# A change to a kernel

A Trainium2 kernel in Tile for eight cores. Each change is traced through the code before it is run; then its result is given, and at the end why.

## The inputs

From the reference program:

~~~python
kernel_name = 'mk_macaron_d1_jaxref_r8_068b1b'
_drawn_inputs = setup_float32
def setup_float32(seed: int=0):
    np.random.seed(seed)
    _w = jnp.asarray
    def _L0_attn_setup():
        import jax, jax.numpy as jnp
        import numpy as np
        HEADS = 16
        PHI = (1.0 + np.sqrt(5.0)) / 2.0
        def phi_bias(L):
            pos = jnp.arange(L, dtype=jnp.float32) * PHI % 1.0
            dist = jnp.abs(pos[:, None] - pos[None, :])
            return jnp.log(jnp.exp(-dist) + 1e-08)
        key = jax.random.key(0)
        k1, k2, k3, k4 = jax.random.split(key, 4)
        B, L, D = (2, 256, 128)
        x = jax.random.normal(k1, (B, L, D), dtype=jnp.float32)
        w_qkv = jax.random.normal(k2, (D, 3 * D), dtype=jnp.float32) * D ** (-0.5)
        w_proj = jax.random.normal(k3, (D, D), dtype=jnp.float32) * D ** (-0.5)
        b_proj = jax.random.normal(k4, (D,), dtype=jnp.float32) * 0.01
        return {'x': x, 'w_qkv': w_qkv, 'w_proj': w_proj, 'b_proj': b_proj}
    _L0_attn_in = _L0_attn_setup()
    def _L0_ffn_setup():
        import jax, jax.numpy as jnp
        import numpy as np
        DIM = 128
        HIDDEN = 512
        E = 8
        B, S = (2, 512)
        key = jax.random.key(0)
        ks = jax.random.split(key, 8)
        sd = 1.0 / np.sqrt(DIM)
        sh = 1.0 / np.sqrt(HIDDEN)
        return {'x': jax.random.normal(ks[0], (B, S, DIM), dtype=jnp.float32), 'router_w': jax.random.uniform(ks[1], (DIM, E), jnp.float32, -sd, sd), 'router_b': jax.random.uniform(ks[2], (E,), jnp.float32, -sd, sd), 'w1': jax.random.uniform(ks[3], (E, DIM, 2 * HIDDEN), jnp.float32, -sd, sd), 'b1': jax.random.uniform(ks[4], (E, 2 * HIDDEN), jnp.float32, -sd, sd), 'w2': jax.random.uniform(ks[5], (E, HIDDEN, DIM), jnp.float32, -sh, sh), 'b2': jax.random.uniform(ks[6], (E, DIM), jnp.float32, -sh, sh)}
    _L0_ffn_in = _L0_ffn_setup()
    _d = {'L0_attn_x': _L0_attn_in['x'], 'L0_attn_w_qkv': _L0_attn_in['w_qkv'], 'L0_attn_w_proj': _L0_attn_in['w_proj'], 'L0_attn_b_proj': _L0_attn_in['b_proj'], 'L0_ffn_router_w': _L0_ffn_in['router_w'], 'L0_ffn_router_b': _L0_ffn_in['router_b'], 'L0_ffn_w1': _L0_ffn_in['w1'], 'L0_ffn_b1': _L0_ffn_in['b1'], 'L0_ffn_w2': _L0_ffn_in['w2'], 'L0_ffn_b2': _L0_ffn_in['b2']}
    _x0 = _d['L0_attn_x']
    _d['L0_attn_x'] = jax.random.normal(jax.random.fold_in(jax.random.key(0), 1), (4, 1024, 128), dtype=_x0.dtype)
    del _x0
    return _d
def setup_float32(seed=0):
    import zlib
    import numpy as np
    out = dict(_drawn_inputs(seed))
    spreads = {}
    factors = {'L0_attn_b_proj': 3.85, 'L0_ffn_b1': 3.219}
    for name, (base, spread) in spreads.items():
        noise = np.random.default_rng([zlib.crc32(name.encode()), seed]).standard_normal(out[name].shape)
        drawn = base * np.exp(spread * noise) if base else spread * noise
        out[name] = jnp.asarray(drawn.astype(out[name].dtype))
    for name, factor in factors.items():
        out[name] = (out[name] * factor).astype(out[name].dtype)
    return out
def setup_inputs():
    return {k: jnp.asarray(v).astype(jnp.bfloat16) for k, v in setup_float32(0).items()}
~~~

## The kernel

This version passes the check below.

~~~python
from contextlib import nullcontext
import numpy as np
import ml_dtypes
import concourse.bass as bass
import concourse.tile as tile
from concourse import mybir
from concourse.replica_groups import get_cc_xor_peer_info
BF = mybir.dt.bfloat16
F16 = mybir.dt.float16
F32 = mybir.dt.float32
I32 = mybir.dt.int32
AF = mybir.ActivationFunctionType
ALU = mybir.AluOpType
AX = mybir.AxisListType
ET = mybir.EngineType
H, DH, D, L, E, HID = 16, 8, 128, 1024, 8, 512
SCALE = DH ** -0.5
EPS = 1e-5
SAFE = 75.0
CAP = 64
G8 = [list(range(8))]
def input_shard_spec():
    return {"L0_attn_x": ("core_a", ("core_b", "hbm"), None)}
def _tables():
    phi = np.float32((1.0 + np.sqrt(5.0)) / 2.0)
    pos = (np.arange(L, dtype=np.float32) * phi) % np.float32(1.0)
    w = np.exp(-np.abs(pos[:, None] - pos[None, :])) + np.float32(1e-8)
    p = np.arange(128)
    tok = [np.concatenate([256 * q + 2 * p + f for f in range(2)]) for q in range(4)]
    mult = np.zeros((4, 128, 8, 256), np.float32)
    qrow = np.zeros((4, 2, 128, 1024), np.float32)
    for q in range(4):
        k = np.concatenate([tok[q ^ j] for j in range(4)])
        for kt in range(8):
            mult[q, :, kt, :] = w[np.ix_(k[128 * kt:128 * kt + 128], tok[q])]
        for f in range(2):
            qrow[q, f] = np.log(w[np.ix_(256 * q + 2 * p + f, k)]) / np.float32(SCALE)
    return mult.reshape(4, 128, 2048).astype(ml_dtypes.bfloat16), qrow
def kernel(tc: tile.TileContext, ins: dict, outs: list) -> None:
    nc = tc.nc
    x_in, out = ins["L0_attn_x"], outs[0]
    rw_in, rb_in = ins["L0_ffn_router_w"], ins["L0_ffn_router_b"]
    w1_in, b1_in, w2_in, b2_in = ins["L0_ffn_w1"], ins["L0_ffn_b1"], ins["L0_ffn_w2"], ins["L0_ffn_b2"]
    wqkv_in, wp_in, bp_in = ins["L0_attn_w_qkv"], ins["L0_attn_w_proj"], ins["L0_attn_b_proj"]
    bf16 = ml_dtypes.bfloat16
    mult_np, qrow_np = _tables()
    hd = np.arange(128)
    misc = np.zeros((128, 185), np.float32)
    misc[:, 0:8] = np.arange(8)
    misc[:, 8] = (hd % 32) == 8
    misc[:, 9:25] = (hd[:, None] // 8) == np.arange(16)[None, :]
    misc[:, 25:153] = (hd[:, None] // 8) == (hd[None, :] // 8)
    misc[:, 153:161] = CAP * np.arange(8)
    misc[:, 161:165] = hd[:, None] + 128 * np.arange(4)[None, :]
    misc[:, 181:185] = (hd[:, None] // 32) == np.arange(4)[None, :]
    consts = np.zeros((128, 920), np.float32)
    consts[:, 0:128] = np.eye(128)
    consts[:, 128:256] = hd[:, None] < hd[None, :]
    consts[0:8, 256:768] = np.arange(512)[None, :] // CAP == np.arange(8)[:, None]
    consts[0:2, 768:896] = np.arange(128)[None, :] // CAP == np.arange(2)[:, None]
    consts[0, 896:912] = CAP * (np.arange(16) % 8)
    consts_d = nc.inline_tensor(consts.astype(bf16), name="consts_d")
    iota_d = nc.inline_tensor(np.tile(np.arange(512, dtype=np.float16), (128, 1)), name="iota_d")
    misc_d = nc.inline_tensor(misc, name="misc_d")
    mult_d = nc.inline_tensor(mult_np, name="mult_d")
    qrow_d = nc.inline_tensor(qrow_np, name="qrow_d")
    quarter = nc.sync.partition_id() % 4
    with (
        tc.sbuf_pool(name="const", bufs=1) as cp,
        tc.sbuf_pool(name="work", bufs=3) as wk,
        tc.sbuf_pool(name="two", bufs=2) as wk2,
        tc.sbuf_pool(name="slow", bufs=1) as sp1,
        tc.sbuf_pool(name="pbp", bufs=8) as ppool,
        tc.psum_pool(name="pbig", bufs=2) as pbig,
        tc.psum_pool(name="pav", bufs=1) as pav,
        tc.psum_pool(name="pmm", bufs=3) as pmm,
    ):
        x_sb = [cp.tile([128, 2, 128], BF, name=f"x_sb{c}") for c in range(2)]
        for c in range(2):
            nc.sync.dma_start(x_sb[c][:], x_in[c, :, :].rearrange("(p f) d -> p f d", f=2))
        con = cp.tile([128, 920], BF, name="con")
        nc.scalar.dma_start(con[:], consts_d[:, :])
        identb, upper, e8, e2 = con[:, 0:128], con[:, 128:256], con[:, 256:768], con[0:2, 768:896]
        baser = con[0:1, 896:920]
        rwb = cp.tile([128, 8], BF, name="rwb")
        nc.scalar.dma_start(rwb[:], rw_in[:, :])
        rbb = cp.tile([128, 8], BF, name="rbb")
        nc.scalar.dma_start(rbb[:], rb_in[:].unsqueeze(0).to_broadcast([128, 8]))
        misc_sb = cp.tile([128, 185], F32, name="misc_sb")
        nc.scalar.dma_start(misc_sb[:], misc_d[:, :])
        iota8, onecol, hsel, blk = misc_sb[:, 0:8], misc_sb[:, 8:9], misc_sb[:, 9:25], misc_sb[:, 25:153]
        base8, pcol, quad = misc_sb[:, 153:161], misc_sb[:, 161:165], misc_sb[:, 181:185]
        iota = cp.tile([128, 512], F16, name="iota")
        nc.scalar.dma_start(iota[:], iota_d[:, :])
        wqkv_sb = cp.tile([128, 384], BF, name="wqkv_sb")
        nc.scalar.dma_start(wqkv_sb[:], wqkv_in[:, :])
        b1_sb = cp.tile([128, 1024], BF, name="b1_sb")
        wz = cp.tile([128, 512], BF, name="wz")
        ones = cp.tile([128, 128], BF, name="ones")
        nc.vector.memset(ones[:], 1.0)
        nc.vector.memset(wz[:], 0.0)
        nc.vector.memset(b1_sb[:], 0.0)
        nc.scalar.dma_start(b1_sb[0:8, :], b1_in[:, :])
        b2_sb = cp.tile([8, 128], BF, name="b2_sb")
        nc.scalar.dma_start(b2_sb[:], b2_in[:, :])
        b2p = cp.tile([2, 512], BF, name="b2p")
        nc.scalar.dma_start(b2p[:].rearrange("j (s d) -> j s d", s=4), b2_in[:, :].rearrange("(s j) d -> j s d", j=2))
        w1_sb = [cp.tile([128, 2, 1024], BF, name=f"w1_sb{i}") for i in range(4)]
        for i in range(4):
            nc.sync.dma_start(w1_sb[i][:], w1_in[2 * i:2 * i + 2, :, :].rearrange("e d f -> d e f"))
        w2_sb = [cp.tile([128, 8, 128], BF, name=f"w2_sb{i}") for i in range(4)]
        for i in range(4):
            nc.sync.dma_start(w2_sb[i][:], w2_in[:, i * 128:(i + 1) * 128, :].rearrange("e p d -> p e d"))
        wp_sb = cp.tile([128, 128], BF, name="wp_sb")
        nc.sync.dma_start(wp_sb[:], wp_in[:, :])
        bpb = cp.tile([128, 128], BF, name="bpb")
        nc.sync.dma_start(bpb[:], bp_in[:].unsqueeze(0).to_broadcast([128, 128]))
        wmul = cp.tile([128, 8, 256], BF, name="wmul")
        nc.sync.dma_start(wmul[:].rearrange("p k q -> p (k q)"),
                          mult_d[bass.ds(quarter, 1), :, :].rearrange("o p k -> (o p) k"))
        negh = cp.tile([128, 2], F32, name="negh")
        nc.vector.memset(negh[:], -0.5)
        zer = cp.tile([1, 512], BF, name="zer")
        nc.vector.memset(zer[:], 0.0)
        wq_pad = cp.tile([128, 2, 16, 32], BF, name="wq_pad")
        nc.vector.memset(wq_pad[:], 0.0)
        v_sb = [cp.tile([128, 8, 16, 9], BF, name=f"v_sb{c}") for c in range(2)]
        fin = [cp.tile([128, 8, 256], BF, name=f"fin{c}") for c in range(2)]
        for c in range(2):
            nc.vector.memset(v_sb[c][:, :, :, 8:9], 1.0)
        identf = cp.tile([128, 128], F32, name="identf")
        nc.vector.tensor_copy(identf[:], identb)
        rwf = cp.tile([128, 8], F32, name="rwf")
        nc.vector.tensor_copy(rwf[:], rwb[:])
        prw = pmm.tile([128, 512], F32, name="prw", tag="mm")
        nc.tensor.matmul(prw[:, 0:8], lhsT=ones[:], rhs=rwb[:], start=True, stop=True)
        rwc = cp.tile([128, 8], F32, name="rwc")
        nc.vector.scalar_tensor_tensor(rwc[:], prw[:, 0:8], -1.0 / D, rwf[:], ALU.mult, ALU.add)
        b2x = cp.tile([8, 128], BF, name="b2x")
        b2y = cp.tile([2, 512], BF, name="b2y")
        flag = cp.tile([128, 1], I32, name="flag")
        wide = [False]
        def bank(tag):
            t = pmm.tile([128, 512], F32, name=tag, tag="mm")
            return t[:, :]
        def pair(tag, big):
            if not (big and wide[0]):
                return bank("pg" + tag), bank("pa" + tag)
            t = pbig.tile([128, 1024], F32, name="ph" + tag, tag="big")
            return t[:, 0:512], t[:, 512:1024]
        def set_wide(on):
            wide[0] = on
        def copy(act, o, i):
            return nc.scalar.copy(o, i) if act else nc.vector.tensor_copy(o, i)
        def warm(n):
            if aux:
                for _ in range(n):
                    nc.tensor.matmul(aux[0][:, 256:512], lhsT=ones[:], rhs=wz[:, 0:256], start=True, stop=True)
        aux = []
        def set_warm(on):
            aux[:] = [pav.tile([128, 512], F32, name="aux", tag="av")] if on else []
        def after(ins):
            return tc.issue_after(ins.ins) if ins is not None else nullcontext()
        def padding(r):
            nc.scalar.activation(b2y[:], b2p[:], AF.Copy, scale=2.0)
            nc.scalar.activation(b2x[:], b2_sb[:], AF.Copy, scale=2.0)
            with after(lastpow[0]):
                nc.gpsimd.tensor_copy(wq_pad[:, :, :, 0:8],
                                      wqkv_sb[:, 0:256].rearrange("p (s h d) -> p s h d", s=2, h=16))
        def bound():
            gp = aux[0]
            with after(ra["mc"]):
                for s_ in range(2):
                    ws = wqkv_sb[:, 128 * s_:128 * s_ + 128]
                    nc.tensor.matmul(gp[:, 128 * s_:128 * s_ + 128], lhsT=ws, rhs=ws, start=True, stop=True)
            gr = cp.tile([128, 2, 128], F32, name="gr")
            nc.scalar.copy(gr[:].rearrange("p s k -> p (s k)"), gp[:, 0:256])
            gm = cp.tile([128, 2, 128], F32, name="gm")
            nc.gpsimd.tensor_tensor(gm[:], gr[:], blk.unsqueeze(1).to_broadcast([128, 2, 128]), ALU.mult)
            yield
            cur = (gm[:, 1, :], gm[:, 0, :])
            big = cp.tile([128, 2], F32, name="bigb")
            for lv in range(3):
                nc.tensor.matmul(gp[:, 0:128], lhsT=cur[1], rhs=cur[0], start=True, stop=True)
                nc.tensor.matmul(gp[:, 128:256], lhsT=cur[0], rhs=cur[1], start=True, stop=True)
                nx = cp.tile([128, 256], F32, name=f"gx{lv}")
                nc.scalar.copy(nx[:], gp[:, 0:256])
                yield
                if lv == 1:
                    nr, nx = nx, cp.tile([128, 256], F32, name="gxc")
                    nc.gpsimd.tensor_scalar(nx[:], nr[:], 1e4, -1e4, ALU.min, ALU.max)
                    ab = cp.tile([128, 128], F32, name="gab")
                    nc.gpsimd.tensor_tensor(ab[:], nx[:, 0:128], nx[:, 0:128], ALU.mult)
                    nc.vector.tensor_reduce(big[:, 0:1], ab[:], AX.X, ALU.max)
                    yield
                cur = (nx[:, 0:128], nx[:, 128:256])
            tr = cp.tile([128, 128], F32, name="gtr")
            nc.gpsimd.tensor_tensor(tr[:], cur[0], cur[1], ALU.mult)
            gs = cp.tile([128, 1], F32, name="gs")
            nc.vector.tensor_reduce(gs[:], tr[:], AX.X, ALU.add)
            yield
            nc.tensor.matmul(gp[:, 0:16], lhsT=gs[:].to_broadcast([128, 128]), rhs=hsel, start=True, stop=True)
            nc.tensor.matmul(gp[:, 128:256], lhsT=big[:, 0:1].to_broadcast([128, 128]), rhs=identf[:],
                             start=True, stop=True)
            fm = cp.tile([128, 2], F32, name="gfm")
            nc.vector.tensor_reduce(fm[:, 0:1], gp[:, 0:16], AX.X, ALU.max)
            nc.vector.tensor_reduce(fm[:, 1:2], gp[:, 128:256], AX.X, ALU.max)
            ok = cp.tile([128, 2], F32, name="gok")
            nc.vector.tensor_scalar(ok[:, 0:1], fm[:, 0:1], (SAFE / (1.01 * 128 * SCALE)) ** 16, None, ALU.is_le)
            nc.vector.tensor_scalar(ok[:, 1:2], fm[:, 1:2], 1e6, None, ALU.is_le)
            safe = cp.tile([128, 1], F32, name="safe")
            nc.vector.tensor_tensor(safe[:], ok[:, 0:1], ok[:, 1:2], ALU.mult)
            nc.vector.tensor_scalar(flag[:], safe[:], 0.5, None, ALU.is_lt)
            yield
        def load_flag(t, engines):
            return nc.values_load(t[0:1, 0:1], engines=engines, min_val=0, max_val=1,
                                  skip_runtime_bounds_check_because="the flag is the result of a comparison")
        lastpow = [None]
        lastmm = [None]
        def ln_stats(xv, tag, first=None):
            st = wk.tile([128, 2, 6], F32, name="st_" + tag, tag="st")
            mv = wk.tile([128, 2, 2], F32, name="mv_" + tag, tag="mv")
            with after(first):
                for i in range(2):
                    nc.vector.bn_stats(st[:, i, :], xv[:, i, :])
            for i in range(2):
                nc.vector.bn_aggr(mv[:, i, :], st[:, i, :])
            ve = wk.tile([128, 2], F32, name="ve_" + tag, tag="ve")
            nc.vector.tensor_scalar(ve[:], mv[:, :, 1], EPS, None, ALU.add)
            rs = wk.tile([128, 2], F32, name="rs_" + tag, tag="rs")
            lastpow[0] = nc.gpsimd.tensor_tensor(rs[:], ve[:], negh[:], ALU.pow)
            return mv, rs
        def turn(xv, tag, act):
            pt = pmm.tile([128, 1024], BF, name=f"pt_{tag}", tag="mm")
            for i in range(2):
                nc.tensor.transpose(pt[:, i * 128:(i + 1) * 128], xv[:, i, :], identb)
            xT = wk.tile([128, 256], F32, name=f"xT_{tag}", tag="xT")
            copy(act, xT[:], pt[:, 0:256])
            return xT
        def route(xv, turned, tag, r, lone):
            mv, rs = ln_stats(xv, tag, r.get("first"))
            xnb = wk.tile([128, 2, 128], BF, name=f"xnb_{tag}", tag="xnb")
            def normed(eng):
                for i in range(2):
                    r["cb"] = eng.tensor_scalar(xnb[:, i, :], xv[:, i, :], mv[:, i, 0:1], rs[:, i:i + 1],
                                                ALU.subtract, ALU.mult)
            if not lone:
                normed(nc.gpsimd)
            xT = turned()
            pl = bank(f"pl_{tag}")
            for i in range(2):
                ml = nc.tensor.matmul(pl[:, 8 * i:8 * i + 8], lhsT=xT[:, i * 128:(i + 1) * 128], rhs=rwc[:],
                                      start=True, stop=True)
            if lone:
                with after(ml):
                    warm(lone)
            yield
            lg = wk.tile([128, 2, 8], F32, name=f"lg_{tag}", tag="lg")
            for i in range(2):
                nc.vector.scalar_tensor_tensor(lg[:, i, :], pl[:, 8 * i:8 * i + 8], rs[:, i:i + 1], rbb[:],
                                               ALU.mult, ALU.add)
            yield
            mx = wk.tile([128, 2, 8], F32, name=f"mx_{tag}", tag="mx")
            ix = wk.tile([128, 2, 8], mybir.dt.uint32, name=f"ix_{tag}", tag="ix")
            for i in range(2):
                nc.vector.max(mx[:, i, :], lg[:, i, :])
            for i in range(2):
                nc.vector.max_index(ix[:, i, :], mx[:, i, :], lg[:, i, :])
            mk = wk.tile([128, 2, 8], F32, name=f"mk_{tag}", tag="mk")
            mkb = wk.tile([128, 2, 8], BF, name=f"mkb_{tag}", tag="mkb")
            for t in (mkb, mk):
                mo = nc.vector.tensor_tensor(t[:], iota8.unsqueeze(1).to_broadcast([128, 2, 8]),
                                        ix[:, :, 0:1].to_broadcast([128, 2, 8]), ALU.is_equal)
            if lone:
                with after(mo):
                    normed(nc.vector)
            yield
            pc = bank(f"pc_{tag}")
            nc.tensor.matmul(pc[:, 0:24], lhsT=ones[0:1, :], rhs=baser, start=True, stop=False, skip_group_check=True)
            for lo, w, i in ((0, upper, 0), (8, upper, 1), (8, ones[:], 0), (16, ones[:], 0), (16, ones[:], 1)):
                r["mc"] = nc.tensor.matmul(pc[:, lo:lo + 8], lhsT=w, rhs=mkb[:, i, :], start=False, stop=True,
                                           skip_group_check=True)
            if lone:
                with after(r["mc"]):
                    warm(4)
            pm = wk.tile([128, 2, 8], F32, name=f"pm_{tag}", tag="pm")
            nc.vector.tensor_tensor(pm[:], pc[:, 0:16].rearrange("p (n e) -> p n e", e=8), mk[:], ALU.mult)
            slot = wk.tile([128, 2], F32, name=f"slot_{tag}", tag="slot")
            nc.vector.tensor_reduce(slot[:], pm[:], AX.X, ALU.add)
            yield
            pp = wk.tile([128, 2, 512], BF, name=f"pp_{tag}", tag="pp")
            for i in range(2):
                nc.vector.tensor_scalar(pp[:, i, :], iota[:], slot[:, i:i + 1], None, ALU.is_equal)
            cm = wk.tile([128, 1], F32, name=f"cm_{tag}", tag="cm")
            nc.vector.tensor_reduce(cm[:], pc[:, 16:24], AX.X, ALU.max)
            ov = cp.tile([128, 1], I32, name=f"ov_{tag}")
            nc.vector.tensor_scalar(ov[:], cm[:], CAP + 0.5, None, ALU.is_gt)
            r.update(xnb=xnb, mk=mk, slot=slot, pp=pp, ov=ov)
            yield
        def ffn(r, xv, dst, tag, act):
            px = bank(f"px_{tag}")
            for i in range(2):
                nc.tensor.matmul(px, lhsT=r["xnb"][:, i, :], rhs=r["pp"][:, i, :], start=i == 0, stop=i == 1)
            xs = wk2.tile([128, 512], BF, name=f"xs_{tag}", tag="xs")
            copy(act, xs[:], px)
            yield
            pT = wk2.tile([128, 4, 256], BF, name=f"pT_{tag}", tag="pT")
            uT = wk2.tile([128, 4, 512], BF, name=f"uT_{tag}", tag="uT")
            yield
            for hc in range(4):
                if hc == 1:
                    sr = bank(f"sr_{tag}")
                    with after(mh):
                        for i in range(2):
                            nc.tensor.matmul(sr[:, 128 * i:128 * i + 128],
                                             lhsT=r["slot"][:, i:i + 1].to_broadcast([128, 128]), rhs=identf[:],
                                             start=True, stop=True)
                    srs = wk2.tile([128, 256], F16, name=f"srs_{tag}", tag="srs")
                    nc.vector.tensor_copy(srs[:], sr[:, 0:256])
                pg, pa = pair(f"_{tag}{hc}", hc != 2)
                for s_ in (1, 0):
                    cs = slice(512 * s_ + 128 * hc, 512 * s_ + 128 * hc + 128)
                    ph = pg if s_ else pa
                    nc.tensor.matmul(ph, lhsT=b1_sb[:, cs], rhs=e8, start=True, stop=True)
                    for e in range(8):
                        mh = nc.tensor.matmul(ph[:, CAP * e:CAP * e + CAP], lhsT=w1_sb[e // 2][:, e % 2, cs],
                                         rhs=xs[:, CAP * e:CAP * e + CAP], start=False, stop=True,
                                         skip_group_check=True)
                        if e == 3:
                            yield
                    if s_:
                        th = wk.tile([128, 512], BF, name=f"th_{tag}{hc}", tag="th")
                        nc.scalar.activation(th[:], pg, AF.Tanh, scale=0.5)
                    else:
                        nc.vector.scalar_tensor_tensor(uT[:, hc, :], th[:], 1.0, pa, ALU.add, ALU.mult)
                        for s2 in ((), (0, 1), (2,), (3,))[hc]:
                            nc.vector.tensor_scalar(pT[:, s2, :], srs[:], pcol[:, s2:s2 + 1], None, ALU.is_equal)
                    yield
            py = bank(f"py_{tag}")
            nc.tensor.matmul(py, lhsT=e2, rhs=b2y[:], start=True, stop=True)
            yield
            for hc in range(4):
                for s_ in range(4):
                    for j in range(2):
                        e = 2 * s_ + j
                        nc.tensor.matmul(py[64 * j:64 * j + 64, 128 * s_:128 * s_ + 128],
                                         lhsT=uT[:, hc, CAP * e:CAP * e + CAP], rhs=w2_sb[hc][:, e, :],
                                         start=False, stop=True, tile_position=(0, 64 * j), skip_group_check=True)
                if hc % 2:
                    yield
            ys = wk2.tile([128, 512], BF, name=f"ys_{tag}", tag="ys")
            copy(act, ys[:], py)
            yield
            po = bank(f"po_{tag}")
            for i in range(2):
                for s_ in range(4):
                    lastmm[0] = nc.tensor.matmul(
                        po[:, 128 * i:128 * i + 128], lhsT=pT[:, s_, 128 * i:128 * i + 128],
                        rhs=ys[:, 128 * s_:128 * s_ + 128], start=s_ == 0, stop=s_ == 3)
            nc.vector.scalar_tensor_tensor(dst[:], po[:, 0:256].rearrange("p (n d) -> p n d", n=2), 0.25, xv[:],
                                           ALU.mult, ALU.add)
            yield
        def dense(r, xv, dst, tag):
            xnb, mk = r["xnb"], r["mk"]
            for i in range(2):
                dg = sp1.tile([128, 8, 128], BF, name=f"dg_{tag}{i}", tag="dg")
                for e in range(8):
                    nc.vector.tensor_scalar(dg[:, e, :], identb, mk[:, i, e:e + 1], None, ALU.mult)
                xm = sp1.tile([128, 1024], BF, name=f"xm_{tag}{i}", tag="xm")
                for q in range(2):
                    px = pmm.tile([128, 512], F32, name=f"dpx_{tag}{i}{q}", tag="mm")
                    nc.tensor.matmul(px[:], lhsT=xnb[:, i, :],
                                     rhs=dg[:, 4 * q:4 * q + 4, :].rearrange("p e t -> p (e t)"),
                                     start=True, stop=True)
                    nc.vector.tensor_copy(xm[:, 512 * q:512 * q + 512], px[:])
                pm = pmm.tile([128, 512], F32, name=f"dpm_{tag}{i}", tag="mm")
                nc.tensor.transpose(pm[0:8, 0:128], mk[:, i, :], identf[:])
                mkT = sp1.tile([8, 128], BF, name=f"mkT_{tag}{i}", tag="mkT")
                nc.vector.tensor_copy(mkT[:], pm[0:8, 0:128])
                th = wk.tile([128, 512], BF, name=f"dth_{tag}{i}", tag="th")
                u = sp1.tile([128, 512], BF, name=f"u_{tag}{i}", tag="u")
                for q in (1, 0):
                    hs = slice(512 * q, 512 * q + 512)
                    ph = pmm.tile([128, 512], F32, name=f"dph_{tag}{i}{q}", tag="mm")
                    nc.tensor.matmul(ph[:], lhsT=mkT[:], rhs=b1_sb[0:8, hs], start=True, stop=False)
                    for e in range(8):
                        nc.tensor.matmul(ph[:], lhsT=xm[:, 128 * e:128 * e + 128],
                                         rhs=w1_sb[e // 2][:, e % 2, hs], start=False, stop=e == 7)
                    if q:
                        nc.scalar.activation(th[:], ph[:], AF.Tanh, scale=0.5)
                    else:
                        nc.vector.scalar_tensor_tensor(u[:], th[:], 1.0, ph[:], ALU.add, ALU.mult)
                pu = pmm.tile([128, 1024], BF, name=f"dpu_{tag}{i}", tag="mm")
                for hc in range(4):
                    nc.tensor.transpose(pu[:, hc * 128:(hc + 1) * 128], u[:, hc * 128:(hc + 1) * 128], identb)
                uT = sp1.tile([128, 512], BF, name=f"duT_{tag}{i}", tag="duT")
                nc.vector.tensor_copy(uT[:], pu[:, 0:512])
                ym = sp1.tile([128, 1024], BF, name=f"ym_{tag}{i}", tag="ym")
                for q in range(2):
                    py = pmm.tile([128, 512], F32, name=f"dpy_{tag}{i}{q}", tag="mm")
                    for hc in range(4):
                        nc.tensor.matmul(py[:], lhsT=uT[:, hc * 128:(hc + 1) * 128],
                                         rhs=w2_sb[hc][:, 4 * q:4 * q + 4, :].rearrange("p e d -> p (e d)"),
                                         start=hc == 0, stop=hc == 3)
                    nc.vector.tensor_copy(ym[:, 512 * q:512 * q + 512], py[:])
                po = pmm.tile([128, 512], F32, name=f"dpo_{tag}{i}", tag="mm")
                nc.tensor.matmul(po[:, 0:128], lhsT=mkT[:], rhs=b2x[:], start=True, stop=False)
                for e in range(8):
                    nc.tensor.matmul(po[:, 0:128], lhsT=dg[:, e, :], rhs=ym[:, 128 * e:128 * e + 128],
                                     start=False, stop=e == 7)
                nc.vector.scalar_tensor_tensor(dst[:, i, :], po[:, 0:128], 0.25, xv[:, i, :], ALU.mult, ALU.add)
        def spill(r, xv, dst, tag):
            full = load_flag(r["ov"], [ET.PE, ET.DVE, ET.Activation])
            with tc.If(full > 0):
                dense(r, xv, dst, tag)
        x1 = [cp.tile([128, 2, 128], F32, name=f"x1_{c}") for c in range(2)]
        x1b = [cp.tile([128, 2, 128], F32, name=f"x1b{c}") for c in range(2)]
        xkT = [cp.tile([128, 256], BF, name=f"xkT{c}") for c in range(2)]
        peer = [cp.tile([128, 3, 256], BF, name=f"peer{c}") for c in range(2)]
        qm = [cp.tile([128, 2, 4, 2, 256], BF, name=f"qm{c}") for c in range(2)]
        kT = [cp.tile([128, 4, 1024], BF, name=f"kT{c}") for c in range(2)]
        def source(c, kp):
            return peer[c][:, kp - 1, :] if kp else xkT[c][:]
        def heads(c, kp, s_, act, g2s=(0, 1)):
            for g2 in g2s:
                pk = bank(f"pk{c}{kp}{s_}{g2}")
                for g in range(2):
                    lw = wq_pad[:, s_, 8 * g2 + 4 * g:8 * g2 + 4 * g + 4, :].rearrange("p h d -> p (h d)")
                    nc.tensor.matmul(pk[:, 256 * g:256 * g + 256], lhsT=lw, rhs=source(c, kp), start=True, stop=True)
                src = pk.rearrange("p (g q) -> p g q", g=2)
                a = act if act is not None else g2 == 0
                if s_ == 0:
                    qs = wk.tile([128, 2, 256], BF, name=f"qs{c}{g2}", tag="qs")
                    copy(a, qs[:], src)
                    for j in range(4):
                        nc.vector.tensor_scalar(qm[c][:, g2, j, :, :], qs[:], quad[:, j:j + 1], None, ALU.mult)
                else:
                    o = kT[c][:, 2 * g2:2 * g2 + 2, 256 * kp:256 * kp + 256]
                    if a:
                        nc.scalar.activation(o, src, AF.Identity, bias=onecol)
                    else:
                        nc.vector.tensor_scalar(o, src, onecol, None, ALU.add)
                yield
        def values(c, kp, act):
            pv = bank(f"pv{c}{kp}")
            for f in range(2):
                nc.tensor.matmul(pv[:, f * 128:(f + 1) * 128], lhsT=source(c, kp)[:, f * 128:(f + 1) * 128],
                                 rhs=wqkv_sb[:, 256:384], start=True, stop=True)
            copy(act, v_sb[c][:, 2 * kp:2 * kp + 2, :, 0:8],
                 pv[:, 0:256].rearrange("p (f h d) -> p f h d", f=2, h=16))
            yield
        def exchange(c):
            mv, rs = ln_stats(x1[c], f"m{c}")
            pw = lastpow[0]
            if aux:
                with after(lastmm[0]):
                    warm(16)
            yield
            xn2 = wk.tile([128, 2, 128], BF, name=f"xn2_{c}", tag="xn2")
            for f in range(2):
                nc.vector.tensor_scalar(xn2[:, f, :], x1[c][:, f, :], mv[:, f, 0:1], rs[:, f:f + 1],
                                        ALU.subtract, ALU.mult)
            yield
            pk = pmm.tile([128, 1024], BF, name=f"pkx{c}", tag="mm")
            for f in range(2):
                nc.tensor.transpose(pk[:, f * 128:(f + 1) * 128], xn2[:, f, :], identb)
            nc.vector.tensor_copy(xkT[c][:], pk[:, 0:256])
            with tc.collective(replica_groups=G8, shared_outs=[peer[c][:]], sems=1, stream=f"kv{c}") as cc:
                (recv,) = cc.sems
                inc = 0
                for arm in tc.SwitchCoreId([ET.Pool]):
                    inc = 0
                    for j in (1, 2, 3):
                        pi = get_cc_xor_peer_info(arm.logical, j, node_id_4=arm.node_id_4)
                        cc.remote_dma(peer[c][:, j - 1, :], xkT[c][:], remote_sem=recv, pid=pi.peer_pid,
                                      routing_id=pi.peer_routing_id, dma_engine_mask=pi.peer_dma_mask)
                        inc += bin(pi.peer_dma_mask).count("1")
                cc.wait_inc(recv, inc, acquire=[peer[c][:]])
            with after(pw):
                for f in range(2):
                    nc.gpsimd.tensor_tensor(x1b[c][:, f, :], x1[c][:, f, :], bpb[:], ALU.add)
                nc.gpsimd.memset(fin[c][:], 0.0)
            yield
        def true_max(c):
            for f in range(2):
                bq = sp1.tile([128, 1024], F32, name=f"bq{c}{f}", tag="bq")
                nc.sync.dma_start(bq[:], qrow_d[bass.ds(quarter, 1), f, :, :].rearrange("o p k -> (o p) k"))
                mp = sp1.tile([128, 16, 32], BF, name=f"mp{c}{f}", tag="mp")
                nc.vector.memset(mp[:], 0.0)
                ms = sp1.tile([128, 16], F32, name=f"ms{c}{f}", tag="ms")
                for h in range(16):
                    g, r = h // 4, 32 * (h % 4)
                    sj = sp1.tile([128, 1024], F32, name=f"sj{c}{f}{h}", tag="sj")
                    for i in range(2):
                        sx = pmm.tile([128, 512], F32, name=f"sx{c}{f}{h}{i}", tag="mm")
                        nc.tensor.matmul(sx[:], lhsT=qm[c][r:r + 32, g // 2, h % 4, g % 2, 128 * f:128 * f + 128],
                                         rhs=kT[c][r:r + 32, g, 512 * i:512 * i + 512], start=True, stop=True,
                                         tile_position=(r, 0))
                        nc.vector.tensor_tensor(sj[:, 512 * i:512 * i + 512], sx[:], bq[:, 512 * i:512 * i + 512],
                                                ALU.add)
                    nc.vector.tensor_reduce(ms[:, h:h + 1], sj[:], AX.X, ALU.max)
                nc.vector.tensor_scalar(mp[:, :, 8], ms[:], -1.0, None, ALU.mult)
                for g in range(4):
                    pz = pmm.tile([128, 1024], BF, name=f"pz{c}{f}{g}", tag="mm")
                    nc.tensor.transpose(pz[:, 0:128], mp[:, 4 * g:4 * g + 4, :].rearrange("p h d -> p (h d)"), identb)
                    for j in range(4):
                        rw, fs = slice(32 * j, 32 * j + 32), slice(128 * f, 128 * f + 128)
                        qv = qm[c][rw, g // 2, j, g % 2, fs]
                        nc.vector.tensor_tensor(qv, qv, pz[rw, 0:128], ALU.add)
        def guard(c):
            unsafe = load_flag(flag, [ET.PE, ET.DVE, ET.SP, ET.Activation])
            with tc.If(unsafe > 0):
                for kp in (1, 2, 3):
                    drain(heads(c, kp, 1, False))
                true_max(c)
        def zero_av(c):
            po = pav.tile([128, 512], F32, name=f"poa{c}", tag="av")
            nc.tensor.matmul(po[:, 0:288], lhsT=zer[:, 0:128], rhs=zer[:, 0:288], start=True, stop=False,
                             skip_group_check=True)
            return po
        def attention(c, po):
            def av(kp, g, pbs):
                for j in range(4):
                    h = 4 * g + j
                    for k2 in range(2):
                        for f in range(2):
                            o = 144 * f + 9 * h
                            nc.tensor.matmul(po[:, o:o + 9], lhsT=pbs[j // 2][:, k2, j % 2, 128 * f:128 * f + 128],
                                             rhs=v_sb[c][:, 2 * kp + k2, h, :], start=False,
                                             stop=kp == 3 and k2 == 1, skip_group_check=True)
            pend = []
            for kp in range(4):
                for g in range(4):
                    pbs = []
                    for hp in range(2):
                        t = f"{c}{kp}{g}{hp}"
                        sc = pbig.tile([128, 2, 2, 256], F32, name="sc" + t, tag="big")
                        for k2 in range(2):
                            ks = slice(256 * kp + 128 * k2, 256 * kp + 128 * k2 + 128)
                            nc.tensor.matmul(sc[:, k2, :, :], lhsT=kT[c][:, g, ks],
                                             rhs=qm[c][:, g // 2, 2 * hp:2 * hp + 2, g % 2, :], start=True, stop=True)
                        pb = ppool.tile([128, 2, 2, 256], BF, name="pb" + t, tag="pb")
                        nc.scalar.activation(pb[:], sc[:], AF.Exp, scale=SCALE)
                        nc.vector.tensor_tensor(
                            pb[:], pb[:], wmul[:, 2 * kp:2 * kp + 2, :].unsqueeze(2).to_broadcast([128, 2, 2, 256]),
                            ALU.mult)
                        pbs.append(pb)
                        if hp and pend:
                            av(*pend.pop(0))
                        if hp:
                            pend.append((kp, g, pbs))
                        yield
            for p in pend:
                av(*p)
            yield
        x2 = [cp.tile([128, 2, 128], F32, name=f"x2_{c}") for c in range(2)]
        x3 = [cp.tile([128, 2, 128], BF, name=f"x3_{c}") for c in range(2)]
        x2T = [None, None]
        def project(c, po, act):
            pq = bank(f"pq{c}")
            nc.tensor.matmul(pq[:, 0:256], lhsT=zer[:, 0:128], rhs=zer[:, 0:256], start=True, stop=False,
                             skip_group_check=True)
            for i in range(2):
                nc.tensor.matmul(pq[:, 128 * i:128 * i + 128], lhsT=x1b[c][:, i, :], rhs=identf[:], start=False,
                                 stop=False, skip_group_check=True)
            pov = po[:, 0:288].rearrange("p (f h d) -> p f h d", f=2, h=16)
            rd = wk.tile([128, 2, 16], F32, name=f"rd{c}", tag="rd")
            nc.vector.reciprocal(rd[:], pov[:, :, :, 8])
            an = wk.tile([128, 2, 128], BF, name=f"an{c}", tag="an")
            nc.vector.tensor_tensor(an[:].rearrange("p f (h d) -> p f h d", h=16), pov[:, :, :, 0:8],
                                    rd[:].unsqueeze(3).to_broadcast([128, 2, 16, 8]), ALU.mult)
            yield
            pa2 = pmm.tile([128, 1024], BF, name=f"pa2{c}", tag="mm")
            for i in range(2):
                nc.tensor.transpose(pa2[:, 128 * i:128 * i + 128], an[:, i, :], identb)
            anT = wk.tile([128, 256], BF, name=f"anT{c}", tag="anT")
            nc.vector.tensor_copy(anT[:], pa2[:, 0:256])
            yield
            nc.tensor.matmul(pq[:, 0:256], lhsT=wp_sb[:], rhs=anT[:], start=False, stop=True, skip_group_check=True)
            x2T[c] = wk.tile([128, 256], F32, name=f"x2T{c}", tag="xT")
            nc.scalar.copy(x2T[c][:], pq[:, 0:256])
            pp_ = bank(f"ppr{c}")
            for i in range(2):
                nc.tensor.matmul(pp_[:, 128 * i:128 * i + 128], lhsT=anT[:, 128 * i:128 * i + 128], rhs=wp_sb[:],
                                 start=True, stop=True)
            nc.vector.tensor_tensor(x2[c][:], pp_[:, 0:256].rearrange("p (n d) -> p n d", n=2), x1b[c][:], ALU.add)
            yield
        ov = out[:, :, :].rearrange("(g c) (q p f) d -> c p g q (f d)", g=2, q=4, f=2)
        def gather(c):
            with tc.collective(replica_groups=G8, shared_outs=[fin[c][:]], sems=1, stream=f"fin{c}") as cc:
                (recv,) = cc.sems
                for arm in tc.SwitchCoreId([ET.Pool]):
                    rank = arm.logical % 8
                    if rank:
                        pi = get_cc_xor_peer_info(arm.logical, rank, node_id_4=arm.node_id_4)
                        cc.remote_dma(fin[c][:, rank, :], x3[c][:].rearrange("p f d -> p (f d)"), remote_sem=recv,
                                      pid=pi.peer_pid, routing_id=pi.peer_routing_id, dma_engine_mask=pi.peer_dma_mask)
                    else:
                        inc = 0
                        cc.wait_entry_barrier(synchronizes=[fin[c][:]])
                        for r in range(1, 8):
                            src = get_cc_xor_peer_info(arm.logical ^ r, r, node_id_4=arm.node_id_4)
                            inc += bin(src.peer_dma_mask).count("1")
                        cc.wait_inc(recv, inc, acquire=[fin[c][:]])
            nc.scalar.dma_start(ov[c, :, 0, 0, :], x3[c][:].rearrange("p f d -> p (f d)"))
            nc.sync.dma_start(ov[c, :, 0, 1:4, :], fin[c][:, 1:4, :])
            nc.scalar.dma_start(ov[c, :, 1, :, :], fin[c][:, 4:8, :])
        def drain(gen):
            for _ in gen:
                pass
        def urgent(gen):
            while True:
                with tc.high_priority():
                    if next(gen, 0) == 0:
                        return
                yield
        def chain(*gens):
            for gen in gens:
                yield from gen
        def both(*gens):
            gens = list(gens)
            while gens:
                for gen in list(gens):
                    if next(gen, 0) == 0:
                        gens.remove(gen)
                yield
        def merge(main, filler, n, steps=None):
            acc = 0.0
            while steps is None or steps > 0:
                if next(main, 0) == 0:
                    return
                steps = None if steps is None else steps - 1
                acc += n
                while acc >= 1:
                    next(filler, None)
                    acc -= 1
        def do(fn, *args):
            fn(*args)
            yield
        def own(c):
            for g2 in range(2):
                yield from heads(c, 0, 0, True, (g2,))
                yield from heads(c, 0, 1, True, (g2,))
        def keys_values(c, kps, act):
            for kp in kps:
                yield from heads(c, kp, 1, act)
                yield from values(c, kp, True)
        def second():
            yield from route(x_sb[1], lambda: turn(x_sb[1], "a1", True), "a1", rb, 0)
        def late(c, tag, r, lone):
            yield from route(x2[c], lambda: x2T[c], tag, r, lone)
        ra, rb, r2a, r2b = {}, {}, {}, {}
        set_wide(True)
        set_warm(True)
        warm(12)
        drain(route(x_sb[0], lambda: turn(x_sb[0], "a0", False), "a0", ra, 8))
        padding(ra)
        rtb = second()
        ffb = ffn(rb, x_sb[1], x1[1], "a1", True)
        merge(ffn(ra, x_sb[0], x1[0], "a0", True), both(bound(), rtb), 0.5)
        drain(rtb)
        spill(ra, x_sb[0], x1[0], "a0")
        merge(exchange(0), ffb, 2)
        drain(own(0))
        guard(0)
        set_wide(False)
        set_warm(False)
        po = zero_av(0)
        att = attention(0, po)
        fb = chain(values(0, 0, True), keys_values(0, (1,), None), ffb, do(spill, rb, x_sb[1], x1[1], "a1"), keys_values(0, (2,), None),
                   exchange(1), keys_values(0, (3,), None), own(1), do(guard, 1), values(1, 0, True), keys_values(1, (1, 2, 3), None))
        merge(att, fb, 1.5)
        drain(fb)
        pr = project(0, po, False)
        next(pr)
        po = zero_av(1)
        att = attention(1, po)
        fa = chain(pr, late(0, "b0", r2a, 0), ffn(r2a, x2[0], x3[0], "b0", False))
        merge(att, fa, 1.4, 7)
        merge(att, fa, 0.9, 25)
        drain(fa)
        spill(r2a, x2[0], x3[0], "b0")
        drain(att)
        set_wide(True)
        last = project(1, po, True)
        next(last)
        set_warm(True)
        drain(last)
        drain(late(1, "b1", r2b, 14))
        gather(0)
        drain(ffn(r2b, x2[1], x3[1], "b1", True))
        spill(r2b, x2[1], x3[1], "b1")
        gather(1)
~~~

## The check

Each version is built for the chip and then run in the instruction-level simulator with its race detector on. The run must end, and the outputs must be finite and agree with the reference within bounds. A version can fail by a data race, a semaphore race, a deadlock, NaN or inf, wrong values, a read of memory that it has not written, or a refusal by the build. The simulator fills memory that was never written with NaN and refuses most reads of bytes that still belong to an earlier tile. Tile gives a tile its slot at its first write; tiles of one tag take their slots in the order in which the code first writes them, while other ready work may be reordered; a deadlock over slots is found when the kernel is built.

## Change 1, to the kernel above

~~~diff
--- before.py
+++ after.py
@@ -70,7 +70,7 @@
         tc.sbuf_pool(name="work", bufs=3) as wk,
         tc.sbuf_pool(name="two", bufs=2) as wk2,
         tc.sbuf_pool(name="slow", bufs=1) as sp1,
-        tc.sbuf_pool(name="pbp", bufs=8) as ppool,
+        tc.sbuf_pool(name="pbp", bufs=12) as ppool,
         tc.psum_pool(name="pbig", bufs=2) as pbig,
         tc.psum_pool(name="pav", bufs=1) as pav,
         tc.psum_pool(name="pmm", bufs=3) as pmm,
@@ -535,17 +535,27 @@
                     for hp in range(2):
                         t = f"{c}{kp}{g}{hp}"
                         sc = pbig.tile([128, 2, 2, 256], F32, name="sc" + t, tag="big")
-                        for k2 in range(2):
-                            ks = slice(256 * kp + 128 * k2, 256 * kp + 128 * k2 + 128)
-                            nc.tensor.matmul(sc[:, k2, :, :], lhsT=kT[c][:, g, ks],
-                                             rhs=qm[c][:, g // 2, 2 * hp:2 * hp + 2, g % 2, :], start=True, stop=True)
                         pb = ppool.tile([128, 2, 2, 256], BF, name="pb" + t, tag="pb")
+                        if hp:
+                            for k2, j in ((0, 0), (1, 1), (1, 0), (0, 1)):
+                                r, ks = 64 + 32 * j, 256 * kp + 128 * k2
+                                nc.tensor.matmul(sc[:, j, k2, :], lhsT=kT[c][r:r + 32, g, ks:ks + 128],
+                                                 rhs=qm[c][r:r + 32, g // 2, 2 + j, g % 2, :], start=True, stop=True,
+                                                 tile_position=(r, 0))
+                            pv = pb[:].rearrange("p j k q -> p k j q")
+                        else:
+                            for k2 in range(2):
+                                ks = 256 * kp + 128 * k2
+                                nc.tensor.matmul(sc[:, k2, :, :], lhsT=kT[c][:, g, ks:ks + 128],
+                                                 rhs=qm[c][:, g // 2, 0:2, g % 2, :], start=True, stop=True)
+                            pv = pb[:]
                         nc.scalar.activation(pb[:], sc[:], AF.Exp, scale=SCALE)
-                        nc.vector.tensor_tensor(
-                            pb[:], pb[:], wmul[:, 2 * kp:2 * kp + 2, :].unsqueeze(2).to_broadcast([128, 2, 2, 256]),
-                            ALU.mult)
+                        wm = wmul[:, 2 * kp:2 * kp + 2, :].unsqueeze(1 if hp else 2).to_broadcast([128, 2, 2, 256])
+                        slow = hp == 0 and g % 2 == 0 and (c, kp) != (1, 3)
+                        (nc.gpsimd if slow else nc.vector).tensor_tensor(pb[:], pb[:], wm, ALU.mult)
+                        pb = pv
                         pbs.append(pb)
-                        if hp and pend:
+                        if hp and len(pend) > 1:
                             av(*pend.pop(0))
                         if hp:
                             pend.append((kp, g, pbs))
@@ -667,17 +677,19 @@
         set_warm(False)
         po = zero_av(0)
         att = attention(0, po)
-        fb = chain(values(0, 0, True), keys_values(0, (1,), None), ffb, do(spill, rb, x_sb[1], x1[1], "a1"), keys_values(0, (2,), None),
-                   exchange(1), keys_values(0, (3,), None), own(1), do(guard, 1), values(1, 0, True), keys_values(1, (1, 2, 3), None))
+        fb = chain(values(0, 0, True), keys_values(0, (1, 2), False), ffb, do(spill, rb, x_sb[1], x1[1], "a1"),
+                   keys_values(0, (3,), False), exchange(1), own(1), do(guard, 1), values(1, 0, True),
+                   keys_values(1, (1,), False))
         merge(att, fb, 1.5)
         drain(fb)
         pr = project(0, po, False)
         next(pr)
         po = zero_av(1)
         att = attention(1, po)
-        fa = chain(pr, late(0, "b0", r2a, 0), ffn(r2a, x2[0], x3[0], "b0", False))
-        merge(att, fa, 1.4, 7)
-        merge(att, fa, 0.9, 25)
+        fa = chain(pr, keys_values(1, (2,), False), late(0, "b0", r2a, 0), keys_values(1, (3,), False),
+                   ffn(r2a, x2[0], x3[0], "b0", False))
+        merge(att, fa, 1.5, 8)
+        merge(att, fa, 1, 24)
         drain(fa)
         spill(r2a, x2[0], x3[0], "b0")
         drain(att)
~~~

### Trace

1. The hunks in order.
 - `pbp` goes from 8 to 12 slots of tag `pb`. Each slot is 2·2·256·2 = 2048 B.
 - In `attention`, for `hp`=1 four K=32 row-tiled matmuls replace two K=128 ones, with `sc` and `pb` laid out as (j, k2). `hp`=0 keeps its form.
 - `wmul` is broadcast over dim 1 or dim 2, and some multiplies move to `nc.gpsimd`. The `pbs` entries become APs, and `pend` grows to two groups.
 - The filler `fb` takes keys 1 and 2 of batch 0 early, takes key block 3 before `exchange(1)`, and keeps only block 1 of batch 1.
 - The filler `fa` takes blocks 2 and 3 of batch 1. The merges become 1.5×8 and 1×24.

2. Space. The pool grows by 8192 B.
 - The const pool sums to about 108,200 B. The main parts are w1 16384, w2 8192, qm 16384, kT 16384, fin 8192, v_sb 4608, wmul 4096 and peer 3072.
 - `work` is near 7.8 KB × 3 ≈ 23,600 B, `two` is 17,408, `slow` is about 17,700 and `pbp` is 24,576.
 - The total is near 191,500 B against roughly 212,992 usable, so there is more than 20 KB of margin.

3. Do the row-tiled matmuls compute the same scores? `qm` holds `qs` times `quad[:, j]`, so entry 2+j is zero outside rows 64+32j to 96+32j.
 - The old product over 128 rows therefore had terms only in those 32 rows. The new one reads `kT[c][r:r + 32, g, ks:ks + 128]` and `qm[c][r:r + 32, g // 2, 2 + j, g % 2, :]` with r = 64+32j, which are the same rows.
 - Row 8 of the block (the 1 from `onecol` and the negated maximum from `true_max`) lies in the slice.
 - Shapes are [32,128] and [32,256] into [128,256]. Start partitions 64 and 96 match `tile_position=(r, 0)`. The values are equal.

4. Do two row tiles meet in one PSUM bank? The Trainium skill's PSUM page says different row tiles writing one bank × quadrant collide.
 - `sc` is 4096 B, two banks. `sc[:, j, k2, :]` puts j=0 at bytes 0–2047 and j=1 at 2048–4095.
 - The issue order is (k2,j) = (0,0), (1,1), (1,0), (0,1). Row tile 64 writes only the first bank and row tile 96 only the second.
 - The K=128 matmuls of `hp`=0 go to a different live tile. `av` writes the `pav` bank.
 - A later tile in the same slot must follow the `Exp` that read all four results. No bank has two row tiles in flight.

5. Does the second `start=True` in a bank harm the first? It clears bits, not data. Neither region accumulates afterwards, so the two 256-column halves both stand.

6. Layout after the exp. For `hp`=1, `pb[j,k,q]` is multiplied by `wmul[:, 2kp:2kp+2, :]` with `unsqueeze(1)`: dim 1 (j) is broadcast and dim 2 is k.
 - `pv = pb[:].rearrange("p j k q -> p k j q")`, and `av` reads `[:, k2, j % 2, 128f:128f+128]`. That picks block (j%2, k2), 128 contiguous elements.
 - For `hp`=0 the order is (k2, j) with `unsqueeze(2)`, unchanged.

7. GpSimd operands. The multiply reads `pb` and `wmul` in SBUF and writes `pb` in SBUF. None is in PSUM.
 - It has three free dims, as the existing GpSimd copy into `wq_pad` has. Each core works on its own partitions.
 - The exp before it and `av` after it are linked through the tile, so Tile supplies those waits.

8. Could Pool's waits in `exchange(1)` close a cycle with these multiplies? Pool issues its three sends, then `cc.wait_inc`. A send needs `xkT[1]`, and so `x1[1]`, all traced before.
 - A multiply placed before the sends needs only scores already issued. One placed behind the wait delays only later `av` work.
 - All eight cores run the same order, so each reaches its sends without needing a peer's later step. No cycle appears.

9. Slots of `pb`. With `if hp and len(pend) > 1`, group 0 and group 1 are stored without a pop. In group 2 at `hp`=1 the queue holds two groups (4 tiles) plus 2 current ones, and `av` of group 0 then runs.
 - Six live tiles against 12 slots. At the end two groups remain and `for p in pend` empties them. The last has kp=3, and its stop flag is unaffected.

10. Are batch 0's keys traced before they are read? Attention yields 32 times before the tail. kp=1 starts at step 9, kp=2 at 17, kp=3 at 25.
 - Fills: `values(0,0)` is 1, blocks 1 and 2 take 2–7. `ffn` has 23 yields (2 + 16 + 1 + 2 + 1 + 1), and `merge(exchange(0), ffb, 2)` used 6, so `ffb` takes 8–24.
 - The spill is 25 and block 3 is 26–28. At rate 1.5, 12 fills precede step 9, 24 precede step 17 and 36 precede step 25. Blocks 1, 2 and 3 are all in time, values included.

11. The same for batch 1, where blocks 2 and 3 are now produced during their own attention. Block 1 is finished by `drain(fb)`.
 - In `fa`, `pr` has 2 yields left, block 2 takes fills 3–5, `late` with 5 yields takes 6–10, block 3 takes 11–13, and `ffn` takes 14–36.
 - After step 4 there are 6 fills, so block 2 exists well before step 17. After step 8 there are 12, and step 9 adds the 13th, before step 25.
 - The total is 12 + 24 = 36 fills, exactly the chain.

12. Do the moved reads keep their sources? `peer[1]` is written once, acquired by `cc.wait_inc` in `exchange(1)`, and no later transfer targets it. `keys_values(0,(3,))` reads `peer[0]`, acquired earlier.
 - `guard(1)` still follows `own(1)` and computes blocks 1–3 itself inside its branch before `true_max`. The later rewrite of `kT[1]` gives the same keys.

13. PSUM tag `mm`, three slots. `pq` is held through `pr`, beside `pa2` and then `ppr`. `pr` ends before block 2 asks for a bank.
 - `late` ends, with `pc` read for `cm`, before block 3. Attention takes nothing from `mm`, since `wide` is off in both merges.
 - `heads` with act `False` uses the existing VectorE branch that adds `onecol`.

14. Weighing. No fault follows from the printed lines. The riskiest new access is the pair of row tiles 64 and 96 written back to back. It is closed by `sc[:, j, k2, :]`, which gives each row tile its own bank. Next is the late production of `kT[1]` blocks 2 and 3, closed by `merge(att, fa, 1.5, 8)` with the chain order. The forecast is that the version will pass; a small doubt stays with how the builder treats mixed row-tiled and full matmuls.

Verdict before the run: it passes the check (chance of passing: 88 in 100).

### Result

The version passed the check.

## Why change 1 passed

A near version read memory that it had not written, or went out of bounds:

~~~text
concourse.bass_interp.WorkerFailure: Worker process crashed during simulation: 1 (exit code 1), 2 (exit code 1), 3 (exit code 1), 4 (exit code 1), 5 (exit code 1), 6 (exit code 1), 7 (exit code 1), 8 (exit code 1)
Worker 1 raised RuntimeError: Attempt to read data for sbuf tensor kT0_202 (id: 53) accessed memory that's uninitialized
(The other workers' errors are in this exception's `raised`, and on stderr.)
~~~

From that version to this one:

~~~diff
--- before.py
+++ after.py
@@ -678,8 +678,8 @@
         po = zero_av(0)
         att = attention(0, po)
-        fb = chain(values(0, 0, True), keys_values(0, (1,), False), ffb, do(spill, rb, x_sb[1], x1[1], "a1"), keys_values(0, (2,), False),
-                   exchange(1), keys_values(0, (3,), False), own(1), do(guard, 1), values(1, 0, True),
+        fb = chain(values(0, 0, True), keys_values(0, (1, 2), False), ffb, do(spill, rb, x_sb[1], x1[1], "a1"),
+                   keys_values(0, (3,), False), exchange(1), own(1), do(guard, 1), values(1, 0, True),
                    keys_values(1, (1,), False))
-        merge(att, fb, 1.4)
+        merge(att, fb, 1.5)
         drain(fb)
         pr = project(0, po, False)
~~~

Program order is the weak place. `merge` traces the filler beside `attention`, and a score matmul traced before its key block is written reads unwritten `kT`; the code and the message show this rule.

`kp` 2 starts at attention step 17, after 16 steps. In the near version `ffb` stood before `keys_values(0, (2,), False)`: 1 fill for values, 3 for block 1, 17 left in `ffb`, 1 for the spill, so the two key writes of block 2 were fills 23 and 24. At rate 1.4 only 22 fills had been traced. The message names `kT0_202` as uninitialized and gives no slice, but the counts leave only block 2: block 1's fills 2 to 4 lie within the 11 traced before step 9, and block 3's fills 29 to 31 within the 33 traced before step 25.

Here `keys_values(0, (1, 2), False)` precedes `ffb`, so block 2 takes fills 5 to 7, with 24 traced by step 17. Block 3 takes 26 to 28, with 36 traced by step 25. The kernel before the change had block 2's keys at fills 23 and 24 too, but its 1.5 gave exactly 24.

In batch 1, block 2 ends at fill 5 and block 3 at 13, against 20 and 28 traced before they are read.

The row tiles are the other risk. The PSUM page forbids two row tiles in one bank × quadrant at once; `sc[:, j, k2, :]` gives each its own bank. The simulator pass does not show the chip's behaviour there (not run).

The trace in hindsight. The forecast was right. Step 10 decided it, with step 11 for batch 1: their fill counts (12, 24 and 36; then 36 in all) recount correctly, and step 10's place is where the near version broke. Step 4 rightly closed the bank question.

Step 2's "`two` is 17,408" holds: `xs`, `pT`, `uT`, `srs` and `ys` take 8704 B, so two slots take 17,408 B. The total is near 191,500 B, and the margin exceeds 20 KB.

Step 8 is false in "Pool issues its three sends, then `cc.wait_inc`" and "behind the wait": by default that call executes nothing and holds no engine; later accesses to `peer[1]` wait. Its conclusion of no cycle stands.

Step 13 gives a false reason in "since `wide` is off": `attention` takes its tiles from `pbig` whatever `wide` is, and `wide` only steers `pair` in `ffn`, which with it off takes two `mm` banks. That attention takes nothing from `mm` is still true.

The result settles the doubt about the builder accepting mixed row-tiled and full matmuls.

To carry over. When a filler generator that produces keys is reordered or its `merge` rate altered, count the fills traced before each attention step that first reads a block. When matmuls become row-tiled, check that different row tiles do not write one PSUM bank × quadrant at once.
